# A change to a kernel

A Trainium2 kernel in raw Bass. Each change is traced through the code before it is run; then its result is given, and at the end why.

## The inputs

From the reference program:

~~~python
kernel_name = 'mk_decoder_postln_d2_seqx_r8_329c3f'
~~~

The reference program's inputs, by name, type and shape:

~~~text
x: float32 [32, 128, 128]
ctx_1024: float32 [32, 120, 128]
mask_1x1xSxS2_fk1: float32 [1, 1, 128, 120]
mask_Bx1xSxS2_ff0: float32 [32, 1, 128, 120]
L0_attn_Wq: float32 [128, 128]
L0_attn_Wk: float32 [128, 128]
L0_attn_Wv: float32 [128, 128]
L0_attn_Wc: float32 [128, 128]
L0_attn_terrace_mix: float32 [64]
L0_attn_index_decays: float32 [16, 64]
L0_attn_mega_decays: float32 [16]
L0_xattn_Wq: float32 [128, 128]
L0_xattn_bq: float32 [128]
L0_xattn_Wk: float32 [128, 128]
L0_xattn_bk: float32 [128]
L0_xattn_Wv: float32 [128, 128]
L0_xattn_bv: float32 [128]
L0_xattn_Wo: float32 [128, 128]
L0_xattn_bo: float32 [128]
L0_ffn_router_w: float32 [128, 8]
L0_ffn_w1: float32 [8, 128, 352]
L0_ffn_v1: float32 [8, 128, 352]
L0_ffn_w2: float32 [8, 352, 128]
L0_ffn_bias: float32 [128]
L1_attn_w_qkv: float32 [384, 128]
L1_attn_w_conv1: float32 [128]
L1_xattn_wq: float32 [128, 16, 8]
L1_xattn_wk: float32 [128, 16, 8]
L1_xattn_wv: float32 [128, 16, 8]
L1_xattn_wo: float32 [16, 8, 128]
L1_ffn_weight: float8_e4m3fn [128, 128]
L1_ffn_weight_scale: float32 []
L1_ffn_bias: float32 [128]
~~~

## The kernel

This version passes the check below. Parts that the changes do not touch are left out, as marked.

~~~python
from contextlib import ExitStack
import numpy as np
import concourse.bass as bass
from concourse import mybir
ALU = mybir.AluOpType
ACT = mybir.ActivationFunctionType
AX = mybir.AxisListType
F32 = mybir.dt.float32
F16 = mybir.dt.float16
BF16 = mybir.dt.bfloat16
I32 = mybir.dt.int32
U8 = mybir.dt.uint8
NSEQ, S, D, S2 = 32, 128, 128, 120
H, DH, SEG = 16, 8, 64
NB = 4
NG = NSEQ // NB
NJ, NQ = 4, 4
TERM = 32
NE, FF = 8, 352
# ... lines 20 to 30 left out
DEEP = 4
# ... lines 32 to 34 left out
BIG, SMALL = 2.0 ** 15, 16.0
F16_LOW = -65504.0
WQ, WK, WV, WO = range(4)
def reach(eng, sem, value):
    if isinstance(value, int) and value <= 0:
        return
    eng.wait_ge(sem, value)
def is_slot(i, p):
    return 0 <= i - POSITIONS[p][2] < NG
def slot_at(i, p):
    if p < 0:
        return slot_at(i - 1, p + STEPS) if i else None
    if p >= STEPS or not is_slot(i, p):
        return None
    st, b, late = POSITIONS[p]
    k = sum(is_slot(t, q) for t in range(i + 1) for q in range(STEPS) if t < i or q < p)
    return st, b, i - late, k, k % STEPS
# ... lines 52 to 54 left out
    what, part, late = MISC.get((p, place), (None, 0, 0))
# ... lines 56 to 65 left out
def program(step):
    for i, p in PROGRAM:
        step(i, p)
def bank_uses():
    uses = []
    for i, p in PROGRAM:
        g, h = (slot_at(i, p - lag) for lag in (1, 2))
        for half in range(2):
            uses += [("S", g, 2 * half), ("S", g, 2 * half + 1)] if g else []
# ... lines 75 to 81 stand in the diff
TURN = {(use if use[0] == "X" else (use[0], use[1][3], use[2])): n for n, use in enumerate(USES)}
SLOTS = [slot for i, p in PROGRAM if (slot := slot_at(i, p))]
E_END = {n: max(k for st, b, m, k, u in SLOTS if (st, m) == ("E", n)) for n in range(NG)}
def a_slots(k):
    return sum(slot[0] == "A" for slot in SLOTS if slot[3] < k)
def cross_slots(k):
    return sum(slot[0] != "A" for slot in SLOTS if slot[3] < k)
def decoder(nc, x_d, xT_d, ctxT_d, mask0_d, mask1_d, w_d, bias_d, terrace_d, decay_d, mega_d, rw_d, w1_d, v1_d,
            w2_d, conv_d, w8_d, wscale_d, ident_d, causal_d, block_d, lower_d, out_d):
    with ExitStack() as ctx:
        def sb(name, shape, dt=F32):
            return ctx.enter_context(nc.sbuf_tensor(name, shape, dt))
        def ps(name):
            return ctx.enter_context(nc.psum_tensor(name, [128, 512], F32))
        def sem(name):
            return ctx.enter_context(nc.semaphore(name))
        pR = [ps(f"pR{r}") for r in range(NBANK)]
        pM = ps("pM")
        pO = ps("pO")
        pA, pB, pY = ps("pA"), ps("pB"), ps("pY")
        ident = sb("ident", [128, 128])
        ident16 = sb("ident16", [128, 128], F16)
        ident_big = sb("ident_big", [128, 128], F16)
        ident_small = sb("ident_small", [128, 128], F16)
        ident_bf = sb("ident_bf", [128, 128], BF16)
        causal_bf = sb("causal_bf", [128, 128], BF16)
# ... lines 108 to 113 stand in the diff
        ones = sb("ones", [128, 128])
        w = sb("w", [128, 16, 128])
        bias = sb("bias", [128, 6, 128])
        mask0 = sb("mask0", [128, S2])
        mix = sb("mix", [128, 4])
        decay = sb("decay", [SEG, H])
# ... lines 120 to 131 left out
        half = sb("half", [128, 4])
# ... lines 133 to 144 left out
        mask1 = sb("mask1", [128, NB, S2])
        xcT = sb("xcT", [128, 128])
        qk32 = sb("qk32", [128, DEEP, 2, 128])
        qT32 = sb("qT32", [128, DEEP, SEG])
# ... lines 149 to 162 stand in the diff
        kvm = sb("kvm", [128, 128])
        rsum = sb("rsum", [128, H])
# ... lines 165 to 194 left out
        s_const = sem("s_const")
        s_wtmp, s_ffn_w, s_ffn_split = sem("s_wtmp"), sem("s_ffn_w"), sem("s_ffn_split")
        s_w = sem("s_w")
        s_setup_dve, s_setup_act, s_setup_pe, s_setup_pool = (sem(f"s_setup_{n}") for n in ("dve", "act", "pe", "pool"))
        s_x, s_ctxB, s_ctxE, s_mask1, s_yout_free = sem("s_x"), sem("s_ctxB"), sem("s_ctxE"), sem("s_mask1"), sem("s_yout_free")
        s_xT, s_xT_ev = sem("s_xT"), sem("s_xT_ev")
# ... lines 201 to 209 stand in the diff
        s_rl, s_pcs, s_vp, s_kv, s_kvm, s_lin, s_lin_ev = (sem(n) for n in (
            "s_rl", "s_pcs", "s_vp", "s_kv", "s_kvm", "s_lin", "s_lin_ev"))
        s_y = sem("s_y")
        s_yT, s_yT_ev, s_proj_out = sem("s_yT"), sem("s_yT_ev"), sem("s_proj_out")
        s_res, s_resb, s_stat, s_mv, s_ve, s_rstd = (sem(n) for n in ("s_res", "s_resb", "s_stat", "s_mv", "s_ve", "s_rstd"))
        s_ln = {"A": sem("s_lnA"), "B": sem("s_lnB"), "E": sem("s_lnE")}
        s_gT, s_gT_ev, s_gTl = sem("s_gT"), sem("s_gT_ev"), sem("s_gTl")
        s_rt, s_rt_dve, s_rt_exp = sem("s_rt"), sem("s_rt_dve"), sem("s_rt_exp")
        s_gate, s_val, s_gelu, s_h, s_y2, s_yw, s_acc = (sem(n) for n in (
            "s_gate", "s_val", "s_gelu", "s_h", "s_y2", "s_yw", "s_acc"))
        s_gst, s_gmv, s_gve, s_grs, s_gln = ({s: sem(f"s_{n}{s}") for s in "CDF"}
# ... lines 221 to 223 left out
        s_fpe, s_fdve, s_fact = sem("s_fpe"), sem("s_fdve"), sem("s_fact")
        block = ctx.enter_context(nc.Block())
        def mw(st):
            return S if st == "A" else S2
        def bank_of(what, k, j):
            return pR[TURN[what, k, j] % NBANK]
        def misc_bank(misc):
            return pR[TURN[("X",) + misc] % NBANK]
        def bank_free(eng, turn):
            if turn < NBANK:
# ... lines 234 to 244 stand in the diff
                    eng.wait_ge(s_gT_ev, 2 * n + 2)
                elif what == "router":
                    eng.wait_ge(s_rt_dve, RTD * n + 1)
                elif what == "fp8 xT":
                    eng.wait_ge(s_fact, n + 1)
                elif what == "fp8 product":
                    eng.wait_ge(s_fdve, FDVE * n + 9)
                elif part in (1, 4, 8):
                    eng.wait_ge(s_dact, DACT * n + {1: 1, 4: 3, 8: 4}[part])
                else:
# ... lines 255 to 260 stand in the diff
        RTD = 12
        DPE, DDVE, DACT = 11, 18, 4
        FDVE = 10
        @block.sync
        def _(sp):
            def load_x(n):
                reach(sp, s_ln["A"], NB * n)
                sp.dma_start(x0T[:], xT_d[bass.ds(n * NB, NB)].rearrange("b d t -> d b t")).then_inc(s_x, 16)
                sp.dma_start(x0[:], x_d[bass.ds(n * NB, NB)].rearrange("b t d -> t b d")).then_inc(s_x, 16)
            def load_ctxB(n):
                reach(sp, s_ln["B"], NB * n)
                sp.dma_start(ctxBT[:, :, 0:S2], ctxT_d[bass.ds(n * NB, NB)].rearrange("b d t -> d b t")).then_inc(s_ctxB, 16)
            def load_E(n):
                if n:
# ... lines 275 to 280 stand in the diff
                sp.dma_start(out_d[bass.ds(n * NB, NB)].rearrange("b t d -> t b d"), yout[:]).then_inc(s_yout_free, 16)
            sp.dma_start(w[:, 0:4, :], w_d[0:4].rearrange("m p c -> p m c")).then_inc(s_w, 16)
            load_x(0)
            for dst, src in (
                (ident[:], ident_d), (causal[:], causal_d), (mix[0:SEG, 0:1], terrace_d), (mix[SEG:128, 0:1], terrace_d),
                (decay[:], decay_d), (mega[:], mega_d.partition_broadcast(SEG)), (mask0[:], mask0_d[0, 0]),
                (bias[:].rearrange("p m c -> p (m c)"), bias_d.partition_broadcast(128)),
            ):
                sp.dma_start(dst, src).then_inc(s_const, 16)
            sp.dma_start(wtmp, w1_d.rearrange("e d f -> d e f")).then_inc(s_wtmp, 16)
# ... lines 291 to 314 left out
        def _(pe):
# ... lines 316 to 334 left out
            def front_proj(slot):
# ... lines 336 to 338 left out
                if st == "A":
                    pe.wait_ge(s_x, (n + 1) * 32)
                    pe.matmul(pM[:, 0:384], x0T[:, b, :], wr[:, 0:384], start=True, stop=True)
                    last = pe.matmul(pM[:, 384:448], w[:, base + WQ, :], x0T[:, b, SEG:128], start=True, stop=True)
                else:
# ... lines 344 to 349 left out
                    last = pe.matmul(pM[:, 128:384], (ctxBT if st == "B" else ctxET)[:, b, :],
                                     wr[:, (base + WK) * 128:(base + WO) * 128], start=True, stop=True)
                last.then_inc(s_proj, 1)
            def scores_split(slot):
# ... lines 354 to 356 left out
                if st == "A":
                    pe.wait_ge(s_qT_ev, n * NB + (b + 1))
                for r in range(2):
                    for g in range(NQ):
                        c = (r * NQ + g) * 128
                        last = pe.transpose(m16[:, c:c + 128],
# ... lines 363 to 403 stand in the diff
                pe.wait_ge(s_shift, k + 1)
                if before:
                    pe.wait_ge(s_splitT_ev, before[3] + 1)
                for g in range(NQ):
                    last = pe.transpose(m16[:, 128 * g:128 * g + 128],
                                        split[:, u % 2, 0, NQ * g:NQ * g + NQ].rearrange("p j t d -> p (j t d)"),
                                        ident16[:])
                last.then_inc(s_qT2, 1)
            def scores_T(slot, half):
                st, b, n, k, u = slot
# ... lines 414 to 422 stand in the diff
                    for g in range(NQ):
# ... lines 424 to 450 stand in the diff
                pe.wait_ge(s_exp, 4 * k + 4)
                pe.wait_ge(s_proj_ev, 2 * k + 2)
                reach(pe, s_res, k)
# ... lines 454 to 460 stand in the diff
                st, b, n, k, u = slot
                pe.wait_ge(s_pv_ev, k + 1)
                for g in range(NQ):
                    last = pe.transpose(pO[:, 128 * g:128 * g + 128], oT[:, g, :], ident[:])
                last.then_inc(s_oT, 1)
            def back_pcs(slot):
                st, b, n, k, u = slot
# ... lines 468 to 479 stand in the diff
                    return
                pe.wait_ge(s_vp, 2 * (n * NB + (b + 1)))
                pe.matmul(pO[:, 0:128], qk32[0:SEG, u % DEEP, 1, :], vp[:], start=True, stop=True)
                pe.matmul(pO[SEG:128, 128:128 + H], ones[0:SEG, 0:SEG], pcs[:], start=True, stop=True).then_inc(s_kv, 1)
            def back_lin(slot):
                st, b, n, k, u = slot
                if st != "A":
                    return
                pe.wait_ge(s_kvm, 2 * (n * NB + (b + 1)))
                pe.matmul(pO[SEG:128, 0:128], qT32[:, u % DEEP, :], kvm[:], start=True, stop=True).then_inc(s_lin, 1)
# ... lines 490 to 499 left out
            def ffn_xT(misc):
# ... lines 501 to 503 left out
                for b in range(NB):
                    last = pe.transpose(misc_bank(misc)[:, 128 * b:128 * b + 128], xb[:, b, :], ident[:])
                last.then_inc(s_gT, 1)
            def ffn_router(misc):
# ... lines 508 to 513 left out
                for b in range(NB):
                    last = pe.matmul(misc_bank(misc)[:, NE * b:NE * b + NE], gT32[:, b, :], rw[:], start=True, stop=True)
                last.then_inc(s_rt, 1)
            def expert_out_product(out):
# ... lines 518 to 524 left out
                for b in range(NB):
                    last = pe.matmul(pY[:, 128 * b:128 * b + 128], Hh[0:m, c % 4, 128 * b:128 * b + 128],
                                     w2[0:m, e, q, :], start=(q == 0 and b == 0), stop=(q == 2),
                                     skip_group_check=True)
# ... lines 529 to 553 left out
            def agent(misc):
# ... lines 555 to 557 left out
                def each(out, lhs, rhs):
                    for b in range(NB):
                        last = pe.matmul(out(b), lhs(b), rhs(b), start=True, stop=True)
# ... lines 561 to 563 left out
                if part == 1:
                    pe.wait_ge(s_gln["C"], NB * (n + 1))
                    for b in range(NB):
                        last = pe.transpose(bank[:, 128 * b:128 * b + 128], xc[:, b, :], ident[:])
# ... lines 568 to 594 left out
            def fp8_xT(misc):
# ... lines 596 to 598 left out
                for b in range(NB):
                    last = pe.transpose(misc_bank(misc)[:, 128 * b:128 * b + 128], fq[:, 2, b, :], ident[:])
                last.then_inc(s_fpe, 1)
            def fp8_product(misc):
# ... lines 603 to 605 left out
                for b in range(NB):
                    last = pe.matmul(misc_bank(misc)[:, 128 * b:128 * b + 128], f16T[:, b, :], w8[:], start=True, stop=True)
                last.then_inc(s_fpe, 1)
            def misc_product(i, p, place):
                misc = misc_at(i, p, place)
                if misc is None:
                    return
                if misc[0] == "xT": ffn_xT(misc)
                elif misc[0] == "router": ffn_router(misc)
                elif misc[0] == "agent": agent(misc)
                elif misc[0] == "fp8 xT": fp8_xT(misc)
                else: fp8_product(misc)
            def step(i, p):
                f, g, h, v = (slot_at(i, p - lag) for lag in (0, 1, 2, 3))
                early = v and v[0] != "A"
# ... lines 621 to 628 left out
                misc_product(i, p, 0)
# ... lines 630 to 632 left out
                if early: back_yT(v)
                if v: back_pcs(v)
# ... lines 635 to 655 stand in the diff
            for dst, src in (
                (w[:, 4:16, :], w_d[4:16].rearrange("m p c -> p m c")), (conv[:], conv_d),
# ... lines 658 to 662 left out
            act.activation(mix[:, 1:2], mix[:, 0:1], ACT.Exp, scale=-1.0).then_inc(s_setup_act, 1)
            act.activation(decay[:], decay[:], ACT.Exp).then_inc(s_setup_act, 1)
            act.activation(mega[:], mega[:], ACT.Exp, scale=float(SEG)).then_inc(s_setup_act, 1)
# ... lines 666 to 678 left out
            def front_proj(slot):
                st, b, n, k, u = slot
                if st == "B":
                    return
                act.wait_ge(s_proj, k + 1)
                reach(act, s_proj_out, k - DEEP + 1)
                act.activation(qk32[:, u % DEEP].rearrange("p a c -> p (a c)"), pM[:, 0:256], ACT.Copy)\
                    .then_inc(s_proj_ev, 1)
                act.activation(vaug[:, u % DEEP, :, 0:DH], pM[:, 256:384].rearrange("p (h d) -> p h d", h=H), ACT.Copy)\
                    .then_inc(s_proj_ev, 1)
                if st == "A":
                    act.activation(qT32[:, u % DEEP, :], pM[:, 384:448], ACT.Copy).then_inc(s_qT_ev, 1)
            def scores_split(slot):
                st, b, n, k, u = slot
# ... lines 693 to 714 stand in the diff
                st, b, n, k, u = slot
# ... lines 716 to 726 stand in the diff
                reach(act, s_oT, k)
                act.activation(oT[:].rearrange("p g c -> p (g c)"), pO[:], ACT.Copy).then_inc(s_pv_ev, 1)
            def back_yT(slot):
                st, b, n, k, u = slot
                act.wait_ge(s_yT, k + 1)
                act.activation(yT[:], pO[:, 0:128], ACT.Copy).then_inc(s_yT_ev, 1)
            def ffn_xT(misc):
                n = misc[2]
                act.wait_ge(s_gT, n + 1)
                act.activation(gT32[:].rearrange("p b c -> p (b c)"), misc_bank(misc)[:], ACT.Copy).then_inc(s_gT_ev, 1)
# ... lines 737 to 765 left out
            def misc_product(i, p, place):
                misc = misc_at(i, p, place)
                if misc is None:
                    return
                if misc[0] == "xT": ffn_xT(misc)
                if misc[0] == "fp8 xT": fp8_xT(misc)
                if misc[0] == "agent":
                    if misc[1] == 1: agent_xT(misc)
                    if misc[1] == 2: agent_token(misc[2])
                    if misc[1] == 4: agent_exp(misc, 4, 0, 0)
                    if misc[1] == 8: agent_exp(misc, 10, 2, 2)
            def step(i, p):
                f, g, h, v = (slot_at(i, p - lag) for lag in (0, 1, 2, 3))
                early = v and v[0] != "A"
                if g: scores_split(g)
                expert_gelu(i, p, 0)
                if v: back_oT(v)
                expert_gelu(i, p, 1)
                if h: queries_T(h)
                misc_product(i, p, 0)
# ... lines 786 to 800 stand in the diff
        @block.gpsimd
        def _(pool):
# ... lines 803 to 809 stand in the diff
            pool.memset(half[:], -0.5)
            pool.memset(ones[:], 1.0).then_inc(s_setup_pool, 1)
# ... lines 812 to 814 left out
            def front_split(slot):
                st, b, n, k, u = slot
                pool.wait_ge(s_proj_ev, 2 * k + 2)
                reach(pool, s_splitT, k - 1)
                reach(pool, s_qT2, k - 1)
                qk = qk32[:, u % DEEP].rearrange("p r (h d) -> p r h d", h=H)
                t = split[:, u % 2]
                halves(t[:, :, :, 0, :], qk)
                halves(t[:, 0, :, 1, :], qk[:, 0])
                halves(t[:, 1, :, 2, :], qk[:, 1]).then_inc(s_hi, 1)
# ... lines 825 to 830 stand in the diff
                    pool.wait_ge(s_st, 4 * (E_END[n - 2] + 1))
                big, small = mp1[:, n % 2, 0], mp1[:, n % 2, 1]
                pool.tensor_scalar(big, mask1[:], 1.0 / BIG, F16_LOW, ALU.mult, ALU.max).then_inc(s_mpt, 1)
                pool.wait_ge(s_mpt, 3 * n + 1)
                pool.tensor_scalar(mrest[:], big, BIG, None, ALU.mult).then_inc(s_mpt, 1)
                pool.wait_ge(s_mpt, 3 * n + 2)
                pool.tensor_tensor(mrest[:], mask1[:], mrest[:], ALU.subtract).then_inc(s_mpt, 1)
                pool.wait_ge(s_mpt, 3 * n + 3)
                pool.tensor_scalar(small, mrest[:], 1.0 / SMALL, F16_LOW, ALU.mult, ALU.max).then_inc(s_mp, 2)
# ... lines 840 to 890 left out
            def misc_late(i, p):
# ... lines 892 to 894 left out
                if group_at(i, 3) is not None:
                    if p == 3: fp8_copy(group_at(i, 3))
                    if p == 4: fp8_scaled(group_at(i, 3))
# ... lines 898 to 914 stand in the diff
        @block.vector
        def _(dve):
            done_setup = [0]
            def step(ins):
                done_setup[0] += 1
                ins.then_inc(s_setup_dve, 1)
                dve.wait_ge(s_setup_dve, done_setup[0])
# ... lines 922 to 925 left out
            rs8 = 1.0 / float(np.sqrt(DH))
            for a in (0, 4, 8):
                dve.tensor_scalar(w[:, a, :], w[:, a, :], rs8, None, ALU.mult)
# ... lines 929 to 936 stand in the diff
            step(dve.tensor_scalar(mega[:], mega[:], 0.0, 2.0, ALU.max, ALU.min))
            step(dve.tensor_scalar(mega[:], mega[:], 0.0, None, ALU.mult))
            step(dve.tensor_tensor(decay[:], decay[:], mega[:], ALU.add))
            step(dve.tensor_copy(w8i[:, 0, :], w8raw[:]))
# ... lines 941 to 952 left out
            def front_proj(slot):
                st, b, n, k, u = slot
                if st != "B":
                    return
                dve.wait_ge(s_proj, k + 1)
                reach(dve, s_proj_out, k - DEEP + 1)
                dve.tensor_tensor(qk32[:, u % DEEP].rearrange("p a c -> p (a c)"), pM[:, 0:256],
                                  bias[:, 0:2, :].rearrange("p a c -> p (a c)"), ALU.add).then_inc(s_proj_ev, 1)
                dve.tensor_tensor(vaug[:, u % DEEP, :, 0:DH], pM[:, 256:384].rearrange("p (h d) -> p h d", h=H),
                                  bias[:, 2, :].rearrange("p (h d) -> p h d", h=H), ALU.add).then_inc(s_proj_ev, 1)
# ... lines 963 to 984 stand in the diff
                st, b, n, k, u = slot
                i = u % 2
                na = n * NB + (b + 1)
                dve.wait_ge(s_oT, k + 1)
# ... lines 989 to 995 stand in the diff
                last = dve.tensor_tensor(yo[:, i, :].rearrange("p (h d) -> p h d", h=H), oview()[:, :, 0:DH],
                                         rz[:, i, :].unsqueeze(2).to_broadcast([128, H, DH]), ALU.mult)
                last.then_inc(s_yo, 1)
            def back_vp(slot):
                st, b, n, k, u = slot
# ... lines 1001 to 1010 stand in the diff
                    return
                dve.wait_ge(s_kv, n * NB + (b + 1))
                dve.tensor_scalar(rsum[SEG:128, :], pO[SEG:128, 128:128 + H], EPS, None, ALU.add)\
                    .then_inc(s_kvm, 1)
                dve.tensor_tensor(kvm[:], pO[:, 0:128], block_diag[:], ALU.mult).then_inc(s_kvm, 1)
                na = n * NB + b
                dve.wait_ge(s_kvm, 2 * na + 1)
                dve.reciprocal(rsum[SEG:128, :], rsum[SEG:128, :]).then_inc(s_lin_ev, 1)
                dve.wait_ge(s_lin_ev, 3 * na + 1)
                dve.tensor_scalar(rsum[SEG:128, :], rsum[SEG:128, :], mix[SEG:128, 3:4], None, ALU.mult)\
                    .then_inc(s_lin_ev, 1)
            def back_ylin(slot):
                st, b, n, k, u = slot
                if st != "A":
                    return
                na = n * NB + b
                dve.wait_ge(s_lin_ev, 3 * na + 2)
                dve.wait_ge(s_lin, na + 1)
                dve.tensor_tensor(ylin[SEG:128, :].rearrange("p (h d) -> p h d", h=H),
                                  pO[SEG:128, 0:128].rearrange("p (h d) -> p h d", h=H),
                                  rsum[SEG:128, :].unsqueeze(2).to_broadcast([SEG, H, DH]), ALU.mult)\
                    .then_inc(s_lin_ev, 1)
                dve.wait_ge(s_lin_ev, 3 * na + 3)
                dve.tensor_tensor(yo[SEG:128, u % 2, :], yo[SEG:128, u % 2, :], ylin[SEG:128, :], ALU.add)\
                    .then_inc(s_y, 1)
            def back_res(slot):
# ... lines 1037 to 1113 left out
            def expert_hidden(i, p, x):
                n, r = expert_step(i, p)
                if n is None or r % 2 == 0:
                    return
                c = 4 * (r // 2) + x
                m = CH[c][2]
                dve.wait_ge(s_gelu, n * NC + (c + 1))
                dve.wait_ge(s_val, n * NC + (c + 1))
                reach(dve, s_y2, n * NC + c - 3)
                dve.tensor_tensor(Hh[0:m, c % 4, :], (pA, pB)[x % 2][0:m, :], G[0:m, c % 4, :], ALU.mult).then_inc(s_h, 1)
            def agent(n, part, bank=None):
                def step(number, ins):
                    ins.then_inc(s_ddve, 1)
                    dve.wait_ge(s_ddve, DDVE * n + number)
# ... lines 1128 to 1187 left out
            def misc_product(i, p, place):
                misc = misc_at(i, p, place)
                if misc is None:
                    return
                if misc[0] == "router":
                    router_logits(misc)
                if misc[0] == "fp8 product":
                    fp8_finish(misc)
                if misc[0] == "agent" and misc[1] > 1:
                    agent(misc[2], misc[1], misc_bank(misc))
# ... lines 1198 to 1222 left out
            def step(i, p):
                f, g, v, c = (slot_at(i, p - lag) for lag in (0, 1, 3, 4))
                early = v and v[0] != "A"
                gates = expert_step(i, p)[1] % 2 == 0
                expert_hidden(i, p, 0)
                expert_hidden(i, p, 1)
                if g: scores(g, 0)
                if v: back_y(v)
                if c: last_norm(c)
# ... lines 1232 to 1252 stand in the diff
def kernel(**inputs):
    import concourse.bacc as bacc
# ... lines 1255 to 1288 left out
~~~

## The check

Each version is built for the chip and then run in the instruction-level simulator with its race detector on. The run must end, and the outputs must be finite and agree with the reference within bounds. A version can fail by a data race, a semaphore race, a deadlock, NaN or inf, wrong values, a read of memory that it has not written, or a refusal by the build. The simulator fills memory that was never written with NaN and refuses most reads of bytes that still belong to an earlier tile.

## Change 1, to the kernel above

~~~diff
--- before.py
+++ after.py
@@ -75,7 +75,6 @@
             uses += [("X",) + x for x in (misc_at(i, p, 0),) if x and half == 0]
             uses += [("X",) + x for x in (misc_at(i, p, 1),) if x and half == 1]
             uses += [("T", h, 2 * half), ("T", h, 2 * half + 1)] if h else []
-        uses += [("Q", h, 0), ("Q", h, 1)] if h and h[0] == "A" else []
         uses += [("X",) + x for x in (misc_at(i, p, 2),) if x]
     return uses
 USES = bank_uses()
@@ -108,6 +107,7 @@
         mp0 = sb("mp0", [128, 2, S2], F16)
         mp1 = sb("mp1", [128, 2, 2, NB, S2], F16)
         mrest = sb("mrest", [128, NB, S2])
+        mask0_rest = sb("mask0_rest", [128, S2])
         causal = sb("causal", [128, 128])
         block_diag = sb("block_diag", [128, 128])
         lower = sb("lower", [128, NE * NE + NE])
@@ -149,14 +149,18 @@
         vaug = sb("vaug", [128, DEEP, H, VW])
         split = sb("split", [128, 2, 2, H, 4, DH], F16)
         splitT = sb("splitT", [128, 2, 2, NQ, 128], F16)
-        nmax = sb("nmax", [128, 2, NJ, NQ])
+        sc = sb("sc", [128, NJ, NQ, 128])
+        sc_half = sb("sc_half", [128, NJ, NQ, 64])
+        smax = sb("smax", [128, 2, NJ, NQ])
+        nbig = sb("nbig", [128, NJ, NQ])
         nrest = sb("nrest", [128, NJ, NQ])
         qT2 = sb("qT2", [128, NQ, 128], F16)
-        P = sb("P", [128, 2, NJ, NQ, 128])
-        Pq = sb("Pq", [SEG, 2, NJ, NQ, SEG])
+        P = sb("P", [128, NJ, NQ, 128])
+        Pq = sb("Pq", [128, 2, NJ, NQ, SEG])
         oT = sb("oT", [128, NQ, 128])
         rz = sb("rz", [128, 2, H])
-        carry_w = sb("carry_w", [SEG, H])
+        carry_w = sb("carry_w", [128, NQ * (NJ * 32 + 1)])
+        pcsT = sb("pcsT", [128, SEG])
         yo = sb("yo", [128, 2, 128])
         pcs = sb("pcs", [SEG, H])
         vp = sb("vp", [SEG, 128])
@@ -201,9 +205,11 @@
         s_proj, s_proj_ev, s_qT_ev = sem("s_proj"), sem("s_proj_ev"), sem("s_qT_ev")
         s_hi, s_split = sem("s_hi"), sem("s_split")
         s_splitT, s_splitT_ev = sem("s_splitT"), sem("s_splitT_ev")
-        s_score, s_max, s_piece, s_rest, s_shift = (sem(n) for n in ("s_score", "s_max", "s_piece", "s_rest", "s_shift"))
+        s_score, s_masked, s_half, s_max, s_piece, s_back, s_rest, s_shift = (sem(n) for n in (
+            "s_score", "s_masked", "s_half", "s_max", "s_piece", "s_back", "s_rest", "s_shift"))
         s_qT2, s_qT2_ev = sem("s_qT2"), sem("s_qT2_ev")
         s_st, s_exp, s_first, s_first_exp = (sem(n) for n in ("s_stT", "s_exp", "s_first", "s_first_exp"))
+        s_pcsT, s_pcsT_ev = sem("s_pcsT"), sem("s_pcsT_ev")
         s_pv, s_pv_ev, s_oT = sem("s_pv"), sem("s_pv_ev"), sem("s_oT")
         s_mp, s_mpt, s_zero = sem("s_mp"), sem("s_mpt"), sem("s_zero")
         s_rz, s_rzt, s_yo = sem("s_rz"), sem("s_rzt"), sem("s_yo")
@@ -234,11 +240,9 @@
                 return
             use = USES[turn - NBANK]
             if use[0] == "S":
-                eng.wait_ge(s_max, 4 * use[1][3] + (use[2] + 1))
+                eng.wait_ge(s_masked, 4 * use[1][3] + (use[2] + 1))
             elif use[0] == "T":
                 eng.wait_ge(s_exp, 4 * use[1][3] + (use[2] + 1))
-            elif use[0] == "Q":
-                eng.wait_ge(s_first_exp, 2 * (use[1][2] * NB + use[1][1]) + (use[2] + 1))
             else:
                 _, what, part, n = use
                 if what == "xT":
@@ -255,6 +259,11 @@
                     eng.wait_ge(s_ddve, DDVE * n + {2: 1, 3: 3, 5: 7, 6: 8, 7: 9, 9: 13, 10: 14, 11: 18}[part])
         def heads(t):
             return t.rearrange("p (g j) d -> p j g d", j=NJ)
+        def carry_diagonal():
+            return carry_w[0:SEG, :].rearrange("p (g x) -> p g x", g=NQ)[:, :, 0:NJ * 32]\
+                .rearrange("p g (j c) -> p g j c", c=32)[:, :, :, 0]
+        def carry_block(g, j):
+            return carry_w[:, (g * NJ + j) * 32:(g * NJ + j) * 32 + 32]
         wbase = {"A": 0, "B": 4, "E": 8}
         x_of = {"A": x0, "B": xa, "E": xd}
         dst_of = {"A": xa, "B": xb, "E": xe}
@@ -275,6 +284,8 @@
                     sp.wait_ge(s_proj, E_END[n - 1] + 1)
                 sp.dma_start(ctxET[:, :, 0:S2], ctxT_d[bass.ds(n * NB, NB)].rearrange("b d t -> d b t")).then_inc(s_ctxE, 16)
                 reach(sp, s_mp, 2 * n)
+                if n:
+                    sp.wait_ge(s_masked, 4 * (E_END[n - 1] + 1))
                 sp.dma_start(mask1[:], mask1_d[bass.ds(n * NB, NB)].rearrange("b o t m -> t (b o) m")).then_inc(s_mask1, 16)
             def store(n):
                 sp.wait_ge(s_gln["F"], NB * n + NB)
@@ -363,41 +374,29 @@
                                             split[:, u % 2, r, NQ * g:NQ * g + NQ].rearrange("p j t d -> p (j t d)"),
                                             ident16[:])
                 last.then_inc(s_splitT, 1)
-            def masked(out, st, b, n, cols, of_keys):
+            def masked(out, st, b, n):
                 r = out.rearrange("p (g c) -> p g c", g=NQ)
                 if st == "A":
-                    if of_keys:
-                        pe.matmul(r, causal_bf[:], ident_bf[:].unsqueeze(1).to_broadcast([128, NQ, 128]),
-                                  start=True, stop=False, skip_group_check=True)
-                    else:
-                        pe.matmul(r, ident_bf[:], causal_bf[:].unsqueeze(1).to_broadcast([128, NQ, 128]),
-                                  start=True, stop=False, skip_group_check=True)
+                    pe.matmul(r, causal_bf[:], ident_bf[:].unsqueeze(1).to_broadcast([128, NQ, 128]),
+                              start=True, stop=False, skip_group_check=True)
                     return
                 for part, scaled in enumerate((ident_big, ident_small)):
-                    m = mp0[:, part, :] if st == "B" else mp1[:, n % 2, part, b, :]
-                    if of_keys:
-                        pe.matmul(r, m, scaled[:].unsqueeze(1).to_broadcast([128, NQ, 128]),
-                                  start=part == 0, stop=False, skip_group_check=True)
-                    else:
-                        pe.matmul(r, scaled[:], m.unsqueeze(1).to_broadcast([128, NQ, S2]),
-                                  start=part == 0, stop=False, skip_group_check=True)
+                    pe.matmul(r, mp0[:, part, :] if st == "B" else mp1[:, n % 2, part, b, :],
+                              scaled[:].unsqueeze(1).to_broadcast([128, NQ, 128]),
+                              start=part == 0, stop=False, skip_group_check=True)
             def scores(slot, half):
                 st, b, n, k, u = slot
                 m = mw(st)
                 if half == 0:
                     pe.wait_ge(s_splitT_ev, k + 1)
-                    if st == "E":
-                        pe.wait_ge(s_mp, 2 * n + 2)
                 for j in (2 * half, 2 * half + 1):
                     bank_free(pe, TURN["S", k, j])
-                    masked(bank_of("S", k, j)[:, 0:NQ * m], st, b, n, m, False)
                 for j in (2 * half, 2 * half + 1):
                     r0 = TERM * j
                     out = bank_of("S", k, j)
                     for g in range(NQ):
                         last = pe.matmul(out[:, m * g:m * g + m], splitT[r0:r0 + 24, u % 2, 0, g, :],
-                                         splitT[r0:r0 + 24, u % 2, 1, g, 0:m], start=False, stop=True,
-                                         skip_group_check=True)
+                                         splitT[r0:r0 + 24, u % 2, 1, g, 0:m], start=True, stop=True)
                     last.then_inc(s_score, 1)
             def queries_T(slot, before):
                 st, b, n, k, u = slot
@@ -414,9 +413,11 @@
                 m = mw(st)
                 if half == 0:
                     pe.wait_ge(s_qT2_ev, k + 1)
+                    if st == "E":
+                        pe.wait_ge(s_mp, 2 * n + 2)
                 for j in (2 * half, 2 * half + 1):
                     bank_free(pe, TURN["T", k, j])
-                    masked(bank_of("T", k, j)[0:m, :], st, b, n, 128, True)
+                    masked(bank_of("T", k, j)[0:m, :], st, b, n)
                 for j in (2 * half, 2 * half + 1):
                     r0 = TERM * j
                     out = bank_of("T", k, j)
@@ -424,27 +425,6 @@
                         last = pe.matmul(out[0:m, 128 * g:128 * g + 128], splitT[r0:r0 + 26, u % 2, 1, g, 0:m],
                                          qT2[r0:r0 + 26, g, :], start=False, stop=True, skip_group_check=True)
                     last.then_inc(s_st, 1)
-            def first_scores(slot, odd):
-                st, b, n, k, u = slot
-                if st != "A":
-                    return
-                if odd:
-                    pe.wait_ge(s_first, 4 * (n * NB + b) + 2)
-                for half in range(2):
-                    out = bank_of("Q", k, half)[0:SEG, :]
-                    if not odd:
-                        bank_free(pe, TURN["Q", k, half])
-                        pe.matmul(out.rearrange("p (x c) -> p x c", c=SEG), ident_bf[0:SEG, 0:SEG],
-                                  causal_bf[0:SEG, 0:SEG].unsqueeze(1).to_broadcast([SEG, 2 * NQ, SEG]),
-                                  start=True, stop=False, skip_group_check=True)
-                    j = 2 * half + odd
-                    r0 = TERM * j
-                    for g in range(NQ):
-                        c = (NQ * odd + g) * SEG
-                        last = pe.matmul(out[:, c:c + SEG], qT2[r0:r0 + 26, g, 0:SEG],
-                                         splitT[r0:r0 + 26, u % 2, 1, g, 0:SEG], start=False, stop=True,
-                                         skip_group_check=True)
-                    last.then_inc(s_first, 1)
             def values(slot):
                 st, b, n, k, u = slot
                 m = mw(st)
@@ -454,7 +434,7 @@
                 for g in range(NQ):
                     for j in range(NJ):
                         last = pe.matmul(pO[TERM * j:TERM * j + VW, 128 * g:128 * g + 128],
-                                         vaug[0:m, u % DEEP, NQ * g + j, :], P[0:m, u % 2, j, g, :],
+                                         vaug[0:m, u % DEEP, NQ * g + j, :], P[0:m, j, g, :],
                                          start=True, stop=True)
                 last.then_inc(s_pv, 1)
             def back_oT(slot):
@@ -468,12 +448,19 @@
                 if st != "A":
                     return
                 pe.wait_ge(s_rl, n * NB + (b + 1))
-                pe.wait_ge(s_first_exp, 2 * (n * NB + (b + 1)))
+                pe.wait_ge(s_first_exp, n * NB + (b + 1))
                 pe.wait_ge(s_yo, k + 1)
-                for h in range(H):
-                    last = pe.matmul(pO[0:SEG, h:h + 1], Pq[:, b % 2, h % NJ, h // NJ, :], carry_w[:, h:h + 1],
-                                     start=True, stop=True)
-                last.then_inc(s_pcs, 1)
+                for g in range(NQ):
+                    for j in range(NJ):
+                        last = pe.matmul(pO[32 * j:32 * j + 32, 0:SEG], carry_block(g, j), Pq[:, b % 2, j, g, :],
+                                         start=g == 0, stop=g == NQ - 1, skip_group_check=True)
+                last.then_inc(s_pcsT, 1)
+            def back_pcs_T(slot):
+                st, b, n, k, u = slot
+                if st != "A":
+                    return
+                pe.wait_ge(s_pcsT_ev, n * NB + (b + 1))
+                pe.transpose(pO[0:SEG, 128:256], pcsT[:], ident[:]).then_inc(s_pcs, 1)
             def back_kv(slot):
                 st, b, n, k, u = slot
                 if st != "A":
@@ -635,21 +622,20 @@
                 if gates: expert_products(i, p, 3)
                 else: expert_products(i, p, 2)
                 if h: scores_T(h, 0)
+                if f: front_proj(f)
                 if early: back_out(v)
-                if v: back_kv(v)
+                if v: back_pcs_T(v)
                 if gates: expert_out_product(expert_out(i, p, 0))
                 else: expert_products(i, p, 3)
                 if g: scores(g, 1)
-                if f: front_proj(f)
-                if v: back_lin(v)
+                if v: back_kv(v)
                 misc_product(i, p, 1)
                 expert_out_product(expert_out(i, p, 1))
+                if v: back_lin(v)
                 if h: scores_T(h, 1)
                 if v and not early: back_yT(v)
-                if h: first_scores(h, 0)
+                misc_product(i, p, 2)
                 if v and not early: back_out(v)
-                if h: first_scores(h, 1)
-                misc_product(i, p, 2)
             program(step)
         @block.scalar
         def _(act):
@@ -693,22 +679,20 @@
                 act.wait_ge(s_splitT, k + 1)
                 reach(act, s_st, 4 * k - 4)
                 reach(act, s_score, 4 * k - 4)
-                reach(act, s_first, 4 * a_slots(k - 1))
                 act.activation(splitT[:, u % 2].rearrange("p r g c -> p (r g c)"), m16, ACT.Copy)\
                     .then_inc(s_splitT_ev, 1)
             def queries_T(slot):
                 st, b, n, k, u = slot
                 act.wait_ge(s_qT2, k + 1)
                 reach(act, s_st, 4 * k)
-                reach(act, s_first, 4 * a_slots(k))
                 act.activation(qT2[:].rearrange("p g c -> p (g c)"), m16[:, 0:NQ * 128], ACT.Copy).then_inc(s_qT2_ev, 1)
             def exp(slot, half):
                 st, b, n, k, u = slot
                 if half == 0:
-                    reach(act, s_pv, k - 1)
+                    reach(act, s_pv, k)
                 for j in (2 * half, 2 * half + 1):
                     act.wait_ge(s_st, 4 * k + (j + 1))
-                    act.activation(P[0:mw(st), u % 2, j, :, :],
+                    act.activation(P[0:mw(st), j, :, :],
                                    bank_of("T", k, j)[0:mw(st), :].rearrange("p (g c) -> p g c", g=NQ),
                                    ACT.Exp).then_inc(s_exp, 1)
             def first_exp(slot):
@@ -716,11 +700,15 @@
                 if st != "A":
                     return
                 na = n * NB + b
-                reach(act, s_pcs, na - 1)
-                for half in range(2):
-                    act.wait_ge(s_first, 4 * na + (half + 3))
-                    act.activation(Pq[:, b % 2, 2 * half:2 * half + 2].rearrange("p j g c -> p (j g c)"),
-                                   bank_of("Q", k, half)[0:SEG, :], ACT.Exp).then_inc(s_first_exp, 1)
+                act.wait_ge(s_first, na + 1)
+                t = Pq[0:SEG, b % 2].rearrange("p j g c -> p (j g c)")
+                act.activation(t, t, ACT.Exp).then_inc(s_first_exp, 1)
+            def back_pcs(slot):
+                st, b, n, k, u = slot
+                if st != "A":
+                    return
+                act.wait_ge(s_pcsT, n * NB + (b + 1))
+                act.activation(pcsT[:], pO[:, 0:SEG], ACT.Copy).then_inc(s_pcsT_ev, 1)
             def back_oT(slot):
                 st, b, n, k, u = slot
                 act.wait_ge(s_pv, k + 1)
@@ -786,15 +774,16 @@
                 expert_gelu(i, p, 2)
                 if f: front_xT(f)
                 if early: back_yT(v)
+                if v: back_pcs(v)
                 expert_gelu(i, p, 3)
                 if h: exp(h, 0)
                 if f: front_proj(f)
+                if h: first_exp(h)
                 misc_product(i, p, 1)
                 if p == 0 and group_at(i, 1) is not None:
                     ffn_router(group_at(i, 1))
                 if h: exp(h, 1)
                 if v and not early: back_yT(v)
-                if h: first_exp(h)
                 misc_product(i, p, 2)
             m16 = pM[:].bitcast(F16)
             program(step)
@@ -803,7 +792,9 @@
             for t in (ctxBT, ctxET, vaug):
                 pool.memset(t[:], 0.0).then_inc(s_zero, 1)
             pool.memset(split[:], 0.0).then_inc(s_zero, 1)
-            pool.wait_ge(s_zero, 4)
+            for t in (carry_w, Pq):
+                pool.memset(t[:], 0.0).then_inc(s_zero, 1)
+            pool.wait_ge(s_zero, 6)
             pool.memset(vaug[:, :, :, DH:DH + 1], 1.0)
             pool.memset(split[:, :, 1, :, 3, 0:1], BIG)
             pool.memset(split[:, :, 1, :, 3, 1:2], SMALL)
@@ -825,6 +816,34 @@
                 pool.wait_ge(s_hi, k + 1)
                 pool.tensor_tensor(t[:, 0, :, 2, :], qk[:, 0], t[:, 0, :, 0, :], ALU.subtract)
                 pool.tensor_tensor(t[:, 1, :, 1, :], qk[:, 1], t[:, 1, :, 0, :], ALU.subtract).then_inc(s_split, 1)
+            def larger(slot, half):
+                st, b, n, k, u = slot
+                m2 = mw(st) // 2
+                js = slice(2 * half, 2 * half + 2)
+                pool.wait_ge(s_masked, 4 * k + (2 * half + 2))
+                reach(pool, s_max, 2 * k - 1 + half)
+                pool.tensor_tensor(sc_half[:, js, :, 0:m2], sc[:, js, :, 0:m2], sc[:, js, :, m2:2 * m2], ALU.max)                    .then_inc(s_half, 1)
+            def shift(slot):
+                st, b, n, k, u = slot
+                q = heads(split[:, u % 2, 0, :, 3, :])
+                big, small = q[:, :, :, 0], q[:, :, :, 1]
+                pool.wait_ge(s_max, 2 * k + 2)
+                pool.wait_ge(s_splitT, k + 1)
+                pool.tensor_scalar(big, smax[:, u % 2], -1.0 / BIG, None, ALU.mult).then_inc(s_piece, 1)
+                pool.wait_ge(s_piece, k + 1)
+                pool.tensor_scalar(nbig[:], big, BIG, None, ALU.mult).then_inc(s_back, 1)
+                pool.wait_ge(s_back, k + 1)
+                pool.tensor_tensor(nrest[:], nbig[:], smax[:, u % 2], ALU.add).then_inc(s_rest, 1)
+                pool.wait_ge(s_rest, k + 1)
+                pool.tensor_scalar(small, nrest[:], -1.0 / SMALL, None, ALU.mult).then_inc(s_shift, 1)
+            def first_shift(slot):
+                st, b, n, k, u = slot
+                if st != "A":
+                    return
+                reach(pool, s_pcsT, n * NB + b - 1)
+                pool.tensor_tensor(Pq[0:SEG, b % 2], sc[0:SEG, :, :, 0:SEG],
+                                   smax[0:SEG, u % 2].unsqueeze(3).to_broadcast([SEG, NJ, NQ, SEG]), ALU.subtract)\
+                    .then_inc(s_first, 1)
             def mask_parts(n):
                 pool.wait_ge(s_mask1, 16 * (n + 1))
                 if n >= 2:
@@ -898,17 +917,21 @@
                     if p == 5: fp8_round(group_at(i, 3))
                     if p == 8: group_rstd("F", group_at(i, 3))
             def step(i, p):
-                f, v = (slot_at(i, p - lag) for lag in (0, 3))
+                f, g, h, v = (slot_at(i, p - lag) for lag in (0, 1, 2, 3))
                 early = v and v[0] != "A"
                 gates = expert_step(i, p)[1] % 2 == 0
+                if h: shift(h)
+                if h: first_shift(h)
                 ffn_add(expert_out(i, p, -1))
                 misc_early(i, p)
+                if g: larger(g, 0)
                 if not gates: ffn_add(expert_out(i, p, 0))
                 if early: back_rstd(v)
+                if f: front_split(f)
                 if p == 3 and group_at(i, 1) is not None:
                     ffn_acc(group_at(i, 1))
                 if gates: ffn_add(expert_out(i, p, 0))
-                if f: front_split(f)
+                if g: larger(g, 1)
                 if v and not early: back_rstd(v)
                 misc_late(i, p)
             program(step)
@@ -929,8 +952,8 @@
             dve.tensor_scalar(bias[:, 0, :], bias[:, 0, :], rs8, None, ALU.mult)
             step(dve.tensor_scalar(mask0[:], mask0[:], NEG, None, ALU.mult))
             step(dve.tensor_scalar(mp0[:, 0, :], mask0[:], 1.0 / BIG, F16_LOW, ALU.mult, ALU.max))
-            step(dve.scalar_tensor_tensor(out=mask0[:], in0=mp0[:, 0, :], scalar=-BIG, in1=mask0[:], op0=ALU.mult, op1=ALU.add))
-            step(dve.tensor_scalar(mp0[:, 1, :], mask0[:], 1.0 / SMALL, F16_LOW, ALU.mult, ALU.max))
+            step(dve.scalar_tensor_tensor(out=mask0_rest[:], in0=mp0[:, 0, :], scalar=-BIG, in1=mask0[:], op0=ALU.mult, op1=ALU.add))
+            step(dve.tensor_scalar(mp0[:, 1, :], mask0_rest[:], 1.0 / SMALL, F16_LOW, ALU.mult, ALU.max))
             step(dve.tensor_scalar(mix[:, 1:2], mix[:, 1:2], 1.0, None, ALU.add))
             step(dve.reciprocal(mix[:, 2:3], mix[:, 1:2]))
             step(dve.tensor_scalar(mix[:, 3:4], mix[:, 2:3], -1.0, 1.0, ALU.mult, ALU.add))
@@ -963,22 +986,22 @@
             def scores(slot, half):
                 st, b, n, k, u = slot
                 m = mw(st)
+                if half == 0 and st == "E":
+                    dve.wait_ge(s_mask1, 16 * (n + 1))
+                mask = causal[:] if st == "A" else mask0[:] if st == "B" else mask1[:, b, :]
                 for j in (2 * half, 2 * half + 1):
                     dve.wait_ge(s_score, 4 * k + (j + 1))
-                    dve.tensor_reduce(nmax[:, u % 2, j, :], bank_of("S", k, j)[:, 0:NQ * m].rearrange("p (g c) -> p g c", g=NQ),
-                                      AX.X, ALU.max, negate=True).then_inc(s_max, 1)
-            def shift(slot):
-                st, b, n, k, u = slot
-                q = heads(split[:, u % 2, 0, :, 3, :])
-                big, small = q[:, :, :, 0], q[:, :, :, 1]
-                dve.wait_ge(s_max, 4 * k + 4)
-                dve.wait_ge(s_splitT, k + 1)
-                dve.tensor_scalar(big, nmax[:, u % 2], 1.0 / BIG, None, ALU.mult).then_inc(s_piece, 1)
-                dve.wait_ge(s_piece, k + 1)
-                dve.scalar_tensor_tensor(out=nrest[:], in0=big, scalar=-BIG, in1=nmax[:, u % 2], op0=ALU.mult,
-                                         op1=ALU.add).then_inc(s_rest, 1)
-                dve.wait_ge(s_rest, k + 1)
-                dve.tensor_scalar(small, nrest[:], 1.0 / SMALL, None, ALU.mult).then_inc(s_shift, 1)
+                    reach(dve, s_half, 2 * k - 1 + half)
+                    reach(dve, s_first, a_slots(k))
+                    dve.tensor_tensor(sc[:, j, :, 0:m], bank_of("S", k, j)[:, 0:NQ * m].rearrange("p (g c) -> p g c", g=NQ),
+                                      mask.unsqueeze(1).to_broadcast([128, NQ, m]), ALU.add).then_inc(s_masked, 1)
+            def maxima(slot, half):
+                st, b, n, k, u = slot
+                js = slice(2 * half, 2 * half + 2)
+                dve.wait_ge(s_half, 2 * k + half + 1)
+                reach(dve, s_shift, k - 1)
+                reach(dve, s_first, a_slots(k - 1))
+                dve.tensor_reduce(smax[:, u % 2, js, :], sc_half[:, js, :, 0:mw(st) // 2], AX.X, ALU.max).then_inc(s_max, 1)
             def oview():
                 return pO[:].rearrange("p (h d) -> p h d", h=H)
             def back_y(slot):
@@ -989,7 +1012,8 @@
                 dve.reciprocal(rz[:, i, :], oview()[:, :, DH]).then_inc(s_rz, 1)
                 dve.wait_ge(s_rz, k + 1)
                 if st == "A":
-                    dve.tensor_tensor(carry_w[:], rz[0:SEG, i, :], decay[:], ALU.mult).then_inc(s_rl, 1)
+                    dve.tensor_tensor(carry_diagonal(), rz[0:SEG, i, :].rearrange("p (g j) -> p g j", g=NQ),
+                                      decay[:].rearrange("p (g j) -> p g j", g=NQ), ALU.mult).then_inc(s_rl, 1)
                     dve.wait_ge(s_rl, na)
                     dve.tensor_scalar(rz[:, i, :], rz[:, i, :], mix[:, 2:3], None, ALU.mult).then_inc(s_rzt, 1)
                     dve.wait_ge(s_rzt, na)
@@ -1001,10 +1025,11 @@
                 if st != "A":
                     return
                 dve.wait_ge(s_pcs, n * NB + (b + 1))
-                dve.tensor_tensor(vp[:].rearrange("p (h d) -> p h d", h=H),
-                                  vaug[0:SEG, u % DEEP, :, 0:DH],
-                                  pO[0:SEG, 0:H].unsqueeze(2).to_broadcast([SEG, H, DH]), ALU.mult).then_inc(s_vp, 1)
-                dve.tensor_copy(pcs[:], pO[0:SEG, 0:H]).then_inc(s_vp, 1)
+                carried = pO[0:SEG, 128:256].rearrange("p (j x) -> p x j", j=NJ)[:, 0:NQ, :]
+                dve.tensor_tensor(vp[:].rearrange("p (g j d) -> p g j d", g=NQ, j=NJ),
+                                  vaug[0:SEG, u % DEEP, :, 0:DH].rearrange("p (g j) d -> p g j d", g=NQ),
+                                  carried.unsqueeze(3).to_broadcast([SEG, NQ, NJ, DH]), ALU.mult).then_inc(s_vp, 1)
+                dve.tensor_copy(pcs[:].rearrange("p (g j) -> p g j", g=NQ), carried).then_inc(s_vp, 1)
             def back_kvm(slot):
                 st, b, n, k, u = slot
                 if st != "A":
@@ -1232,21 +1257,22 @@
                 misc_product(i, p, 0)
                 misc(i, p, 0)
                 if not gates: expert_weigh(expert_out(i, p, 0))
+                expert_hidden(i, p, 2)
+                if f: front_proj(f)
+                if early: back_res(v)
                 if v: back_vp(v)
-                expert_hidden(i, p, 2)
-                if early: back_res(v)
-                if v: back_kvm(v)
                 expert_hidden(i, p, 3)
                 if gates: expert_weigh(expert_out(i, p, 0))
+                if g: maxima(g, 0)
                 if g: scores(g, 1)
-                if g: shift(g)
-                if f: front_proj(f)
-                if v: back_ylin(v)
+                if v: back_kvm(v)
                 misc_product(i, p, 1)
                 misc(i, p, 1)
                 expert_weigh(expert_out(i, p, 1))
+                if v: back_ylin(v)
+                misc_product(i, p, 2)
                 if v and not early: back_res(v)
-                misc_product(i, p, 2)
+                if g: maxima(g, 1)
                 misc(i, p, 2)
             dve.wait_ge(s_setup_pool, 1)
             program(step)
~~~

### Trace

1. Hunks in order.
- `bank_uses`: the "Q" turns leave the rotating banks pR.
- New SBUF: `mask0_rest`, `sc`, `sc_half`, `smax`, `nbig`, `pcsT`. `P` loses its double buffer, `Pq` grows to 128 partitions, `carry_w` becomes [128, 516].
- New semaphores: s_masked, s_half, s_back, s_pcsT, s_pcsT_ev.
- `bank_free`: an "S" bank waits on s_masked. `carry_diagonal` and `carry_block` are added.
- SP: the mask1 load also waits on s_masked.
- PE: `scores` drops the mask matmuls, `first_scores` goes, `back_pcs` becomes 16 accumulating matmuls, `back_pcs_T` is added, and the step order changes.
- ACT: s_first waits go, `exp` uses the single P, `first_exp` works in place on Pq, `back_pcs` copies pcsT.
- Pool: memsets of carry_w and Pq, then `larger`, `shift`, `first_shift`.
- DVE: mask0_rest, mask add, `maxima`, new `carry_w` and `vp` views, and a new order.

2. SBUF growth per partition in bytes: sc 4·4·128·4 = 8192; sc_half 4096; P falls from 16384 to 8192; Pq stays 2·16·64·4 = 8192; carry_w grows from 64 to 2064; mask0_rest 480; pcsT 256; small rest. The net is about +7 KiB. The total cannot be formed, since many allocations are left out. The five extra semaphores come out of the 256 on the core, of which some are reserved.

3. carry_w indexing. Row stride per g is 4·32+1 = 129, and the block of (g,j) starts at (4g+j)·32, while the diagonal writes at g·129 + 32j = 128g + 32j + g. Inside block (g,j), [128g+32j, +32), that is column g. So lhsT has one nonzero column g, and the product at partitions 32j..32j+31 puts the result for head 4g+j in row 32j+g. Last block: 15·32+32 = 512 ≤ 516. The last diagonal element is 387+96 = 483, inside. The [:, :, 0:128] then rearrange c=32 is regular.

4. Does `carry_w[:, h]` at rows 64..127 hold anything? Pool memsets all of carry_w and Pq, counted by s_zero up to 6, and the diagonal writes rows 0..63 only. Contraction over 128 rows then adds 0·exp-free zeros: `first_exp` writes only `Pq[0:SEG]`, so rows 64..127 stay 0. Who orders DVE's write after the memset? DVE does `dve.wait_ge(s_setup_pool, 1)` before the program, and the s_setup_pool increment is on `pool.memset(ones...)` after `pool.wait_ge(s_zero, 6)`. Earlier writes are therefore complete.

5. Other s_zero users: none is printed outside the Pool block. The memset order of ctxBT, ctxET, vaug, split is unchanged, and only larger counts appear, so a wait for a lower value such as 2 or 4 would still be met. With several engines not incrementing, Pool increments complete in order.

6. pO accumulation. `back_pcs` writes pO[32j:32j+32, 0:64] with start at g==0. Each j is its own quadrant, so first_mm clears only that bank × quadrant. Four groups, g outer, j inner, live in different quadrants: independent, as the Trainium skill's PSUM page says zero regions are bank × 32-partition quadrant. The start flags clear bits of other pO columns, but those are finished data. Result [128, 64]: partition 32j+g is head 4g+j; other rows are zero. All are written.

7. Transposition: `pe.transpose(pO[0:SEG, 128:256], pcsT[:], ident[:])` with pcsT [128, 64] gives [64, 128], fp32. Matching shapes. `carried` = columns viewed (j x)->x j, x 0..3: element (g, j) at column 32j+g. Correct. `vp` is a 4-D AP on [64, 4, 4, 8] with `carried` broadcast: head h = 4g+j in memory order. Three free dims each. Only one PSUM input. `pcs` likewise matches h order.

8. Who else uses pO meanwhile? Before: pO[0:128] by back_pcs waits s_yo, so oT is consumed by `back_y`. PE order in a step for v=A: back_oT, back_pcs, [scores_T 0], back_pcs_T, back_kv, back_lin, back_yT, back_out, later `values(h)`. back_pcs_T waits s_pcsT_ev, so ACT's copy of columns 0:64 precedes the transpose write in the same bank. back_kv waits s_vp, so DVE reads precede. Kv writes 0:128 and pO[64:128,128:144]; lin writes pO[64:128,0:128] after s_kvm. DVE's `vp` and `pcs` both read PSUM after s_pcs. No engine overlap appears.

9. pcsT overwrite on the next A slot: ACT writes pcsT after s_pcsT na+1, which needs PE's later back_pcs, and PE is in order after the earlier back_pcs_T, whose completion gates s_pcs, s_vp, s_kv, and on to the next s_yo. Ordered. carry_w overwrite at next A: DVE after s_oT k+1, PE completes matmuls in order, so earlier back_pcs is done. pcs, vp are likewise ordered.

10. pM conflict with `front_proj` moved earlier. PE sequence: scores_split and queries_T write m16 = pM as fp16; the new `front_proj(f)` comes after scores_T(h,0), which waits s_qT2_ev, so ACT has copied m16 before. Its x wait and pM guard lie partly in left-out lines. The readers of front_proj: ACT front_proj after exp(h,0); DVE front_proj for B. Next step scores_split waits in left-out lines (s_proj_ev implied through s_split). Closed by s_qT2_ev.

11. ACT/DVE on pM: for st B only DVE reads front_proj's result in pM, for A and E only ACT. Disjoint by slot.

12. Scores. "S" banks: matmul start=True for each g in a bank, same four quadrants, disjoint columns, K=24 rows from r0; each single matmul complete, so clearing bits is harmless. Rows r0..r0+24 omit the shift rows 24,25 — q·k products only. `splitT[r0:r0+24]` for keys N=m columns: out[:, m·g..] has all 128 query rows. Fine. m=120: 4·120 = 480 ≤ 512.

13. DVE `scores` adds mask. Does mask0 keep the raw values? `mask0 *= NEG` then mp0, and mask0_rest takes the residue, so mask0 stays the true mask. For "A", `causal`: is it the additive [query, key] mask? causal_bf is built from it in left-out lines, and was used as ident·causal_bf giving out[p,c]=causal[p,c], query by key. Same orientation. For E, mask1 direct, as Pool's mp1 uses `mask1` times 1/BIG with no NEG; NEG must be in the input or earlier.14. Semaphore arithmetic. `larger` for slot k, half x, waits s_masked 4k+2x+2 and s_max 2k−1+x, the count after slot k−1's maxima of that half: k=1 gives 1 and 2. `maxima` waits s_half 2k+x+1, plus s_shift k−1 and a_slots(k−1), covering smax's reader two slots back. DVE `scores` waits s_half 2k−1+x, so sc is not overwritten under `larger`, and s_first a_slots(k), so not under `first_shift`. Each of these semaphores has one incrementing engine.

15. Shift algebra: big = −smax/2^15 rounded, nbig = big·2^15, nrest = nbig+smax, small = −nrest/16. The sum big·BIG+small·SMALL is −smax. `nrest` is rewritten by slot k only after s_max 2k+2. That includes PE scores(g,1), behind `queries_T(h)`, which waited on slot k−1's s_shift. Pool reads only SBUF.

16. P and Pq. Does the single P get overwritten under `values`? `reach(act, s_pv, k)` covers values(k−1). For Pq, `first_shift` of na waits s_pcsT ≥ na−1, the matmuls of na−2. `first_exp` waits s_first, PE waits s_first_exp. Query rows, key columns and (j, g) match the old Pq.

17. Deadlock trial, one middle step. Pool: shift(h), larger(g,0) after DVE scores(g,0). DVE reaches maxima(g,0) after hidden 3 and back_vp. back_vp needs PE back_pcs_T, after scores_T(h,0), whose banks free through S masked or the previous step's last use. ACT back_pcs stands before exp(h,0). Pool's front_split(f) needs front_proj, now before scores(g,1) on PE and before maxima on DVE. larger(g,1) follows scores(g,1); early back_res precedes maxima(g,0) and late back_res precedes maxima(g,1). PE order S0 S1, X0, T0 T1, S2 S3, X1, T2 T3, X2 equals `bank_uses` without Q. No cycle in printed lines.

18. SP's new wait: mask1 for group n waits s_masked of group n−1's last E slot, one lag after the s_proj wait already there. The call place of `mask_parts` is left out, so a Pool wait issued too early cannot be excluded or shown.

19. Forecast: nothing printed fails. The riskiest new access is the pO chain of back_pcs, closed by s_pcsT_ev and s_pcs; the residual doubts are the place of `mask_parts` and the unseen SBUF total. A pass is expected.

Verdict before the run: it passes the check (chance of passing: 72 in 100).

### Result

The version was refused by the build.

~~~text
AssertionError: tensor_tensor on nc.gpsimd: max with in0 dt.float32, in1 dt.float32 and out dt.float32 has no Pool-engine datapath: with a floating-point out the Pool engine runs only pow, or add, subtract and mult on floating-point inputs (neuron-cc: NCC_IBIR766 "the Pool engine only supports pow/add/subtract/mult for float TensorTensor", or NCC_IXCG966 / NCC_IXCG083 when in0 is a 32- or 64-bit integer); use nc.vector.tensor_tensor
  line 937, in _: program(step)
  line 68, in program: step(i, p)
  line 927, in step: if g: larger(g, 0)
  line 825, in larger: pool.tensor_tensor(sc_half[:, js, :, 0:m2], sc[:, js, :, 0:m2], sc[:, js, :, m2:2 * m2], ALU.max)                    .then_inc(s_half, 1)
~~~

## Trying a fix

The build message says that `tensor_tensor` on `nc.gpsimd` has no Pool datapath for `max` on float32 inputs with a float32 output; pow, add, subtract and mult are allowed. Its own line numbers run from `program(step)` through `if g: larger(g, 0)` to the `ALU.max` in the added `larger`, where `sc` and `sc_half` are F32. The call `larger(g, 1)` has the same fault. The other printed float Pool tensor_tensor calls subtract or add, and Pool's `ALU.max` in `mask_parts` is a tensor_scalar. A repair must take this maximum on DVE and keep guarding `sc`. A subtract-and-clamp form on Pool would round badly beside large masks. Reducing `sc` directly in `maxima` gives the same maximum without `sc_half`; `s_masked` guards its input and `s_max` the next overwrite.

~~~diff
--- before.py
+++ after.py
@@ -151,5 +151,4 @@
         splitT = sb("splitT", [128, 2, 2, NQ, 128], F16)
         sc = sb("sc", [128, NJ, NQ, 128])
-        sc_half = sb("sc_half", [128, NJ, NQ, 64])
         smax = sb("smax", [128, 2, NJ, NQ])
         nbig = sb("nbig", [128, NJ, NQ])
@@ -206,6 +205,6 @@
         s_hi, s_split = sem("s_hi"), sem("s_split")
         s_splitT, s_splitT_ev = sem("s_splitT"), sem("s_splitT_ev")
-        s_score, s_masked, s_half, s_max, s_piece, s_back, s_rest, s_shift = (sem(n) for n in (
-            "s_score", "s_masked", "s_half", "s_max", "s_piece", "s_back", "s_rest", "s_shift"))
+        s_score, s_masked, s_max, s_piece, s_back, s_rest, s_shift = (sem(n) for n in (
+            "s_score", "s_masked", "s_max", "s_piece", "s_back", "s_rest", "s_shift"))
         s_qT2, s_qT2_ev = sem("s_qT2"), sem("s_qT2_ev")
         s_st, s_exp, s_first, s_first_exp = (sem(n) for n in ("s_stT", "s_exp", "s_first", "s_first_exp"))
@@ -817,11 +816,4 @@
                 pool.tensor_tensor(t[:, 0, :, 2, :], qk[:, 0], t[:, 0, :, 0, :], ALU.subtract)
                 pool.tensor_tensor(t[:, 1, :, 1, :], qk[:, 1], t[:, 1, :, 0, :], ALU.subtract).then_inc(s_split, 1)
-            def larger(slot, half):
-                st, b, n, k, u = slot
-                m2 = mw(st) // 2
-                js = slice(2 * half, 2 * half + 2)
-                pool.wait_ge(s_masked, 4 * k + (2 * half + 2))
-                reach(pool, s_max, 2 * k - 1 + half)
-                pool.tensor_tensor(sc_half[:, js, :, 0:m2], sc[:, js, :, 0:m2], sc[:, js, :, m2:2 * m2], ALU.max)                    .then_inc(s_half, 1)
             def shift(slot):
                 st, b, n, k, u = slot
@@ -925,5 +917,4 @@
                 ffn_add(expert_out(i, p, -1))
                 misc_early(i, p)
-                if g: larger(g, 0)
                 if not gates: ffn_add(expert_out(i, p, 0))
                 if early: back_rstd(v)
@@ -932,5 +923,4 @@
                     ffn_acc(group_at(i, 1))
                 if gates: ffn_add(expert_out(i, p, 0))
-                if g: larger(g, 1)
                 if v and not early: back_rstd(v)
                 misc_late(i, p)
@@ -992,5 +982,5 @@
                 for j in (2 * half, 2 * half + 1):
                     dve.wait_ge(s_score, 4 * k + (j + 1))
-                    reach(dve, s_half, 2 * k - 1 + half)
+                    reach(dve, s_max, 2 * k - 1 + half)
                     reach(dve, s_first, a_slots(k))
                     dve.tensor_tensor(sc[:, j, :, 0:m], bank_of("S", k, j)[:, 0:NQ * m].rearrange("p (g c) -> p g c", g=NQ),
@@ -999,8 +989,8 @@
                 st, b, n, k, u = slot
                 js = slice(2 * half, 2 * half + 2)
-                dve.wait_ge(s_half, 2 * k + half + 1)
+                dve.wait_ge(s_masked, 4 * k + (2 * half + 2))
                 reach(dve, s_shift, k - 1)
                 reach(dve, s_first, a_slots(k - 1))
-                dve.tensor_reduce(smax[:, u % 2, js, :], sc_half[:, js, :, 0:mw(st) // 2], AX.X, ALU.max).then_inc(s_max, 1)
+                dve.tensor_reduce(smax[:, u % 2, js, :], sc[:, js, :, 0:mw(st)], AX.X, ALU.max).then_inc(s_max, 1)
             def oview():
                 return pO[:].rearrange("p (h d) -> p h d", h=H)
~~~

No float maximum between two tensors remains on Pool. `maxima` waits for both masked banks of its half, and `scores` waits for s_max 2k-1+half, which the preceding slot's `maxima` of that half reaches, so DVE cannot block itself there. Pool still waits for s_max 2k+2 before `shift` and `first_shift`. SBUF shrinks by 4096 bytes per partition. The refusal may have hidden a fault in the new pO sequence, the unseen mask_parts placement or the space total, so a pass is likely but not certain. Chance of passing: 70 in 100.

The patched version passed the check.

The patched version passed, so the build accepts it and no race, deadlock or wrong value showed; it was not run on a chip. The patch cures the fault: the refused instruction is gone. It gives up the pairwise halving and Pool's share of the maximum. "A repair must take this maximum on DVE" is too strong: the passing run shows that DVE suffices, not that nothing else could. The size of `NEG`, behind "large masks", stands in left-out lines.

## Why change 1 failed

With a floating-point output, Pool's `tensor_tensor` runs only pow, or add, subtract and mult on floating-point inputs; the rule comes from the build message. Opcode, engine and dtype decide, while slots, counts and column ranges play no part. Before the change these lines were safe because no Pool instruction took part in the score maximum: `dve.tensor_reduce` formed it on the Vector engine straight from the score banks.

On a chip. The build refuses this version, so no program exists and nothing reaches a chip.

The trace in hindsight. Step 19's "nothing printed fails" is false, since the `ALU.max` in `larger` is printed. The miss came at step 14, whose counts hold: it took `larger` only for its semaphore counts and never asked whether `ALU.max` is an operation that Pool's `tensor_tensor` has for float32. Step 15 closed with "Pool reads only SBUF", which settles the memory but not the operation.

The printed code showed the engine, the opcode and the dtype. Among the printed Pool `tensor_tensor` calls, `larger` alone asked for an operation other than add or subtract. The Pool `tensor_scalar` calls in `mask_parts` do use `ALU.max`, and the build accepted them, so they were no evidence for `tensor_tensor`.

Step 13 left the scaling of `mask1` open and step 18 the place of `mask_parts`; the patched version ran to the end with right values, so neither doubt hid a failure there. Step 17's finding of no cycle was tested only without `larger`: the patched version has no deadlock, but its Pool program no longer waits for s_masked. Steps 2 and 3 hold in their figures for `carry_w`: 64 bytes before, 2064 after, and a last diagonal index of 3·129 + 96 = 483.

To carry over. When a change gives Pool a float `tensor_tensor`, check the ALU operation itself against what that engine runs (pow, add, subtract, mult by the message), not only memory and semaphores; a `tensor_scalar` with the same operation on Pool is no evidence.
